# A change to a kernel

A Trainium2 kernel in raw Bass. Each change is traced through the code before it is run; then its result is given, and at the end why.

## The inputs

The reference program's inputs, by name, type and shape:

~~~text
x: float32 [12500, 16]
src: int32 [412500]
dst: int32 [412500]
edge_attr_8: float32 [412500, 8]
edge_weight: float32 [412500]
L0_gnn_W1: float32 [32, 16]
L0_gnn_b1: float32 [32]
L0_gnn_W2: float32 [16, 32]
L0_gnn_b2: float32 [16]
L1_gnn_node_enc_w0: float32 [16, 64]
L1_gnn_node_enc_b0: float32 [64]
L1_gnn_node_enc_w1: float32 [64, 64]
L1_gnn_node_enc_b1: float32 [64]
L1_gnn_node_enc_g: float32 [64]
L1_gnn_node_enc_beta: float32 [64]
L1_gnn_edge_enc_w0: float32 [8, 64]
L1_gnn_edge_enc_b0: float32 [64]
L1_gnn_edge_enc_w1: float32 [64, 64]
L1_gnn_edge_enc_b1: float32 [64]
L1_gnn_edge_enc_g: float32 [64]
L1_gnn_edge_enc_beta: float32 [64]
L1_gnn_edge_blk_w0: float32 [2, 192, 64]
L1_gnn_edge_blk_b0: float32 [2, 64]
L1_gnn_edge_blk_w1: float32 [2, 64, 64]
L1_gnn_edge_blk_b1: float32 [2, 64]
L1_gnn_edge_blk_g: float32 [2, 64]
L1_gnn_edge_blk_beta: float32 [2, 64]
L1_gnn_node_blk_w0: float32 [2, 128, 64]
L1_gnn_node_blk_b0: float32 [2, 64]
L1_gnn_node_blk_w1: float32 [2, 64, 64]
L1_gnn_node_blk_b1: float32 [2, 64]
L1_gnn_node_blk_g: float32 [2, 64]
L1_gnn_node_blk_beta: float32 [2, 64]
L1_gnn_dec_w0: float32 [64, 64]
L1_gnn_dec_b0: float32 [64]
L1_gnn_dec_w1: float32 [64, 16]
L1_gnn_dec_b1: float32 [16]
~~~

## The kernel

This version passes the check below. Parts that the changes do not touch are left out, as marked.

~~~python
import itertools
import concourse.bass as bass
from concourse import mybir
from contextlib import ExitStack
F32, I32, BF16, F16 = mybir.dt.float32, mybir.dt.int32, mybir.dt.bfloat16, mybir.dt.float16
ACT = mybir.ActivationFunctionType
ALU = mybir.AluOpType
AX = mybir.AxisListType
N = 12500
E = 412500
C = 98
NP = 128 * C
G = 8
# ... lines 14 to 22 left out
XP = 3
GL, GN = 14, 7
# ... lines 25 to 32 left out
class Mark:
    def __init__(self, sem):
        self.sem, self.base = sem, 0
    def __call__(self, n):
        return self.sem, self.base + n
# ... lines 38 to 41 left out
def build(nc, a, out):
    ctx = ExitStack()
    with ctx:
# ... lines 45 to 69 left out
        ps = [pair[i // 2][:, 512 * (i % 2):512 * (i % 2) + 512] for i in range(6)]
        psw = ctx.enter_context(nc.psum_tensor("psw", [128, 1024], F32))
        ident = sbuf(ctx, "ident", [128, 128])
        iow = sbuf(ctx, "iow", [128, 128])
        iop = sbuf(ctx, "iop", [128, 1])
# ... lines 75 to 85 left out
        e_w1 = [sbuf(ctx, f"e_w1_{i}", [128, 128]) for i in range(3)]
# ... lines 87 to 91 left out
        e_b0 = sbuf(ctx, "e_b0", [128, 1])
        zw = [sbuf(ctx, f"zw{i}", [128, 128]) for i in range(2)]
        gct = [sbuf(ctx, f"gct{i}", [128, 1]) for i in range(2)]
# ... lines 95 to 125 left out
        def newton(eng, y, v, t, m):
# ... lines 127 to 129 left out
            for _ in range(3):
# ... lines 131 to 135 left out
                last = eng.scalar_tensor_tensor(out=y, in0=m, scalar=1.5, in1=y, op0=ALU.add, op1=ALU.mult)
# ... lines 137 to 144 left out
        def tables():
            with ExitStack() as c:
# ... lines 147 to 227 left out
                def pool(eng):
# ... lines 229 to 232 left out
                    eng.iota(iowi[:, :], pattern=[[1, 128]], base=0, channel_multiplier=0).then_inc(g_made.sem, 1)
                    eng.iota(iopi[:, :], pattern=[[0, 1]], base=0, channel_multiplier=1).then_inc(g_made.sem, 1)
                    eng.iota(iogi[:, :], pattern=[[1, GN]], base=0, channel_multiplier=GN).then_inc(g_made.sem, 1)
                    eng.iota(ioti[:, :], pattern=[[128, NB]], base=0, channel_multiplier=1).then_inc(g_made.sem, 1)
                    eng.iota(ionn[:, :], pattern=[[1, 128]], base=0, channel_multiplier=128).then_inc(g_made.sem, 1)
# ... lines 238 to 255 left out
                def dve(eng):
# ... lines 257 to 282 left out
                    eng.tensor_tensor_scan(cum[:, :], one2[:, :], hist[:, :], 0.0, ALU.mult, ALU.add).then_inc(v_made.sem, 1)
# ... lines 284 to 303 left out
                    eng.tensor_tensor(gi[:, :], nn[:, :], cum[:, :], ALU.add).then_inc(v_made.sem, 1)
# ... lines 305 to 327 left out
                    eng.tensor_tensor_scan(runs[:, :], chain[:, :], into, 0.0, ALU.mult, ALU.add).then_inc(v_made.sem, 1)
# ... lines 329 to 341 left out
        def weights():
            with ExitStack() as c:
# ... lines 344 to 370 left out
                d_w, d_wa, d_x, d_dl, d_out = [mark(f"d_{n}") for n in ("w", "wa", "x", "dl", "out2")]
# ... lines 372 to 422 left out
                def act(eng):
                    warm(eng)
                    for i in range(2):
                        eng.dma_start(gct[i][0:64, :], colv(gsrc[i])).then_inc(d_wa.sem, 16)
                        eng.dma_start(gct[i][64:128, :], colv(gsrc[i])).then_inc(d_wa.sem, 16)
# ... lines 428 to 436 left out
                    eng.dma_start(e_b0[0:64, :], colv(a["L1_gnn_edge_enc_b0"])).then_inc(d_wa.sem, 16)
                    eng.dma_start(e_b0[64:128, :], colv(a["L1_gnn_edge_enc_b0"])).then_inc(d_wa.sem, 16)
# ... lines 439 to 478 left out
                def degrees(eng, first, end):
                    for n in range(first, end):
# ... lines 481 to 486 left out
                        eng.tensor_tensor(h, dst, bc(node, [128, DC, 128]), ALU.is_equal)
# ... lines 488 to 492 left out
                        eng.tensor_tensor(cv, cv, ad[:, :, 1:2], ALU.add)
# ... lines 494 to 496 left out
                        eng.tensor_tensor(dv, dv, ad[:, :, 0:1], ALU.add)
# ... lines 498 to 512 left out
                def row_of(eng, to, node):
                    eng.tensor_scalar(to[:, :], node, 1.0 / GL, -(GL - 1) / (2.0 * GL), ALU.mult, ALU.add)
                    eng.drain()
                    eng.tensor_scalar(to[:, :], to[:, :], ROUND, None, ALU.add)
                    eng.drain()
                    eng.tensor_scalar(to[:, :], to[:, :], -ROUND, None, ALU.add)
                    eng.drain()
                def dve(eng):
# ... lines 521 to 535 left out
                    eng.scalar_tensor_tensor(out=colT[:, :], in0=rown[:, :], scalar=-float(GL), in1=colT[:, :].bitcast(I32),
                                             op0=ALU.mult, op1=ALU.add)
# ... lines 538 to 540 left out
                    for i in range(6):
# ... lines 542 to 549 left out
                        diagonal(eng, e_w1[i] if i < 3 else n_w1[i - 3], w1t[i])
# ... lines 551 to 561 left out
                    eng.tensor_scalar(dg[:, :], dsum[:, :], 1.0, None, ALU.add)
# ... lines 563 to 576 left out
        def drive(eng, step, tail):
            for j in range(19):
                step(j, j // 8, j % 8)
            with eng.Fori(2, (NIST - 3) // 8) as i:
                for b in range(3, 11):
                    step(i * 8 + b, i, b)
            for j in range(NIST, NIST + tail):
                step(j, j // 8, j % 8)
        def turns(k, d):
            return (NIST - k + d - 1) // d
        def stage(j, off):
            return not isinstance(j, int) or 0 <= j - off < NIST
        def done(eng, sem, j, off):
            v = j - (off - 1)
            if not isinstance(v, int) or v > 0:
                eng.wait_ge(sem.sem, v + sem.base)
        def landed(eng, sems, n, i, b, off):
            d = len(sems)
            gen = i * (8 // d) + (b - off) // d
            if not isinstance(gen, int) or gen >= 0:
                m = sems[(b - off) % d]
                eng.wait_ge(m.sem, (gen + 1) * (16 * n) + m.base)
        def halves(eng, m, j, off, n):
            v = (j - off) * 2 + n
            if not isinstance(v, int) or v > 0:
                eng.wait_ge(m.sem, v + m.base)
# ... lines 603 to 605 left out
        def onehot(eng, P, columns, j):
            return eng.tensor_tensor(P[:, :, :], bc(columns.rearrange("p (o e) -> p o e", o=1), [128, G, 128]),
                                     bc(dlT[:, bass.ds(j * G, G)].rearrange("p (s o) -> p s o", o=1), [128, G, 128]),
                                     ALU.is_equal)
        L_BW, L_Z, L_PT, L_PRE = 2, 2, 3, 4
        v_p, p_seg, a_seg, a_h, p_pre, p_x, a_sq, v_ln, v_msg = [
            mark(f"e_{n}") for n in ("vp", "pseg", "aseg", "ah", "ppre", "px", "asq", "vln", "vmsg")]
        v_pt, p_rt, v_sum = [mark(f"e_{n}") for n in ("vpt", "prt", "vsum")]
        p_u, v_red, v_tab = [mark(f"e_{n}") for n in ("pu", "vred", "vtab")]
        p_pe, a_he, p_xe, a_sqe, v_lne, p_zt, a_zt = [
# ... lines 616 to 618 left out
        s_g, s_z, s_at, s_so, s_ro, s_dl, s_bw = [[mark(f"e_{n}{b}") for b in range(m)]
                                                  for n, m in (("g", 8), ("z", 4), ("at", 2), ("so", 2), ("ro", 2), ("dl", 2), ("bw", 4))]
# ... lines 621 to 628 left out
        def conv_loop(tag, table, blank=False):
            FG, GA = 16, G - XP
            L_GA, L_LN, L_SEG, L_ST = 3, 5, 6, 7
            held = ys[:, :, :]
            seg_rows = seg16_d.rearrange("w t f -> w (t f)")
            with ExitStack() as c:
                def many(name, shape, dt=F32, n=2):
                    return [sbuf(c, f"{tag}_{name}{b}", shape, dt) for b in range(n)]
                columns = ps[4][:, 0:128]
                ix = many("ix", [128, G], I32, n=8)
                gt = many("gt", [128, G, FG], n=8)
                P = many("P", [128, G, 128], BF16)
                R = many("R", [128, G, FG])
                sg = many("sg", [128, G * FG])
                Oh, dl = many("Oh", [128, GN, XP * 128], BF16), many("dl", [128, 2 * XP * 128], F16)
# ... lines 644 to 650 left out
                def sp(eng):
# ... lines 652 to 656 left out
                    def step(j, i, b):
                        if stage(j, 0) and b % 2 == 0:
                            h = (b // 2) % 2
                            done(eng, v_pt, j, 3)
                            settle(eng, s_m[0])
                            eng.dma_start(dl[h][:, :].rearrange("p (o e) -> p o e", o=2),
                                          hp_d[bass.ds(j, 2), :].partition_broadcast(128)).then_inc(s_dl[h].sem, 16)
                    drive(eng, step, 0)
                    if blank:
                        eng.wait_ge(*s_blank(32))
                def pool(eng):
                    def step(j, i, b):
                        if stage(j, L_GA):
                            k = (b - L_GA) % 8
                            done(eng, v_ix, j, L_GA)
                            done(eng, v_msg, j, L_GA + 8)
                            settle(eng, s_m[1])
                            for s in range(GA):
                                eng.indirect_dma_start(out=gt[k][:, s, :], out_offset=None, in_=table[:, :],
                                                       in_offset=bass.IndirectOffsetOnAxis(ap=ix[k][:, s:s + 1], axis=0),
                                                       ).then_inc(s_g[k].sem, 16)
                    drive(eng, step, L_GA)
                    gather_lasts(eng, seg16_d, FG)
                def dve(eng):
                    eng.tensor_copy(columns, iow[:, :])
# ... lines 682 to 685 left out
                    def chosen(j, k, k8):
                        done(eng, p_u, j, L_LN)
                        for t in range(XP):
                            last = eng.scalar_tensor_tensor(
                                out=own[:, t, :, :], in0=bc(iow[:, 0:GL].rearrange("p (f l) -> p f l", f=1), [128, FG, GL]),
                                scalar=colT[:, bass.ds((j - L_LN) * XP + t, 1)],
                                in1=near_out(k, t).rearrange("p (f l) -> p f l", l=GL), op0=ALU.is_equal, op1=ALU.mult)
# ... lines 693 to 704 left out
                    def step(j, i, b):
                        if stage(j, 0):
                            landed(eng, s_g, GA, i, b, 5)
                            eng.tensor_copy(ix[(b + 3) % 8][:, :], srcT[:, bass.ds((j + 3) * G, G)]).then_inc(v_ix.sem, 1)
                        if stage(j, L_PT):
                            t = b - L_PT
                            h = (t // 2) % 2
                            eng.wait_ge(s_dl[h].sem, (i * 2 + t // 4 + 1) * 16 + s_dl[h].base)
                            done(eng, p_u, j, L_PT + 2)
                            for g in range(GN):
                                last = eng.tensor_scalar(Oh[t % 2][:, g, :], dl[h][:, t % 2 * XP * 128:(t % 2 + 1) * XP * 128],
                                                         iog[:, g:g + 1], None, ALU.is_equal)
                            last.then_inc(v_pt.sem, 1)
                        if stage(j, L_LN):
                            k, k8 = (b - L_LN) % 2, (b - L_LN) % 8
                            chosen(j, k, k8)
                            done(eng, p_seg, j, L_LN + 2)
                            landed(eng, s_g, GA, i, b, L_LN)
                            eng.tensor_tensor(R[k][:, :, :], gt[k8][:, :, :],
                                              bc(ew[:, bass.ds((j - L_LN) * G, G)].rearrange("p (s o) -> p s o", o=1), [128, G, FG]),
                                              ALU.mult)
                            eng.drain()
                            message_parts(eng, k).then_inc(v_msg.sem, 1)
                            onehot(eng, P[k], columns, j - L_LN).then_inc(v_p.sem, 1)
                    drive(eng, step, L_LN)
# ... lines 730 to 741 left out
                def act(eng):
                    warm(eng)
                    def step(j, i, b):
                        if stage(j, L_SEG):
                            k = (b - L_SEG) % 2
                            done(eng, p_seg, j, L_SEG)
                            landed(eng, s_so, 1, i, b, L_SEG + 2)
                            eng.activation(sg[k][:, :], psw[:, 0:G * FG], ACT.Copy).then_inc(a_seg.sem, 1)
                        if stage(j, L_ST):
                            k = (b - L_ST) % 2
                            done(eng, a_seg, j, L_ST)
                            settle(eng, s_m[0])
                            eng.dma_start(seg_rows[:, bass.ds((j - L_ST) * (G * FG), G * FG)], sg[k][:, :]).then_inc(s_so[k].sem, 16)
                    drive(eng, step, L_ST)
                    for k in range(2):
                        eng.wait_ge(*s_so[k](16 * turns(k, 2)))
                def pe(eng):
                    eng.wait_ge(*v_tab(1))
                    def step(j, i, b):
                        if stage(j, L_PRE):
                            k = (b - L_PRE) % 2
                            done(eng, v_pt, j, L_PRE)
                            done(eng, v_red, j, L_PRE + 2)
                            for t in range(XP):
                                for g in range(GN):
                                    for n in range(3):
                                        last = eng.matmul(near_out(k, t), Oh[k][:, g, 128 * t:128 * t + 128],
                                                          part[n][:, g, :, :].rearrange("p f l -> p (f l)"),
                                                          start=g == 0 and n == 0 and t % 2 == 0, stop=g == GN - 1 and n == 2,
                                                          skip_group_check=True)
                            last.then_inc(p_u.sem, 1)
                        if stage(j, L_SEG):
                            k = (b - L_SEG) % 2
                            done(eng, v_p, j, L_SEG)
                            done(eng, v_msg, j, L_SEG)
                            done(eng, a_seg, j, L_SEG + 1)
                            for s in range(G):
                                t = SLOT_TILE[s]
                                for n in range(3):
                                    last = eng.matmul(psw[:, FG * t:FG * t + FG], P[k][:, s, :], Rp[k][:, s, n, :], start=n == 0, stop=n == 2)
                            last.then_inc(p_seg.sem, 1)
                    drive(eng, step, L_SEG)
                in_block(nc, {"gpsimd": pool, "vector": dve, "scalar": act, "tensor": pe, "sync": sp})
                for m in (v_p, p_seg, a_seg, v_pt, v_msg, p_u, v_red):
                    m.passed(NIST)
                v_ix.passed(NIST + 3)
                v_tab.passed(1)
                for k in range(8):
                    s_g[k].passed(16 * GA * turns(k, 8))
                for k in range(2):
                    s_so[k].passed(16 * turns(k, 2))
                    s_dl[k].passed(16 * ((NIT // 2 - k + 1) // 2))
# ... lines 794 to 802 stand in the diff
            w1, b1 = e_w1[blk + 1], blk + 1
            seg_rows = seg_d.rearrange("w t f -> w (t f)")
            with ExitStack() as c:
                def many(name, shape, dt=F32, n=2):
                    return [sbuf(c, f"{tag}_{name}{b}", shape, dt) for b in range(n)]
                columns = ps[4][:, 0:128] if enc else psw[:, 512:640]
                pre, xs_ = ([ps[0], ps[0]], [ps[2], ps[2]]) if enc else (ps[0:2], ps[2:4])
                ix = many("ix", [128, G], I32, n=8)
                gt = many("gt", [128, G, FG], n=8)
                P = many("P", [128, G, 128])
                sg = many("sg", [128, G * FS])
                hT = many("hT", [128, 512])
                ss, vv, yy, tt, mq = [sbuf(c, f"{tag}_{n}", [128, 2 * G]) for n in ("ss", "vv", "yy", "tt", "mq")]
                DZ = 8 if enc else 4
                zt = many("z", [128, 512], n=DZ)
                Pt, dl = many("Pt", [128, G * 128], BF16), many("dl", [128, 2 * G * 128], BF16)
                Bw = many("Bw", [128, G, 192], BF16, n=4)
                if enc:
                    sq = [sbuf(c, f"{tag}_sq", [128, G, 64])] * 2
                    rT = many("rT", [128, 512])
                    at = many("at", [16, 512])
                    RB = spare[:, 0:5120].rearrange("p (n s f) -> p n s f", s=G, f=64)
                    he, sqe = spare[:, 5120:5632], spare[:, 5632:6144].rearrange("p (s f) -> p s f", s=G)
                    R = [RB[:, 8 + k, :, :] for k in range(2)]
                else:
                    sq, R = many("sq", [128, G, 64]), [r[:, :, :] for r in many("R", [128, G, 64])]
                wide = 2 * G if enc else G
                def windows(eng, which, j, b, first):
                    k = (b - L_BW) % 4
                    done(eng, p_pre, j, L_BW + 4)
# ... lines 833 to 839 left out
                def sp(eng):
                    def step(j, i, b):
                        if stage(j, 0) and b % 2 == 0:
                            h = (b // 2) % 2
                            done(eng, v_pt, j, 3)
                            settle(eng, s_m[0])
                            eng.dma_start(dl[h][:, :], dl_d[bass.ds(j * (G * 128), 2 * G * 128)].partition_broadcast(128)
                                          ).then_inc(s_dl[h].sem, 16)
                        if stage(j, 0) and enc:
                            done(eng, p_pe, j, 2)
                            settle(eng, s_m[0])
                            eng.dma_start(at[b % 2][:, :], a["attr_t"][bass.ds(j, 1), :, :].rearrange("o p n -> p (o n)")
                                          ).then_inc(s_at[b % 2].sem, 16)
                        if stage(j, L_BW):
                            windows(eng, mybir.EngineType.SP, j, b, 0)
                    drive(eng, step, L_BW)
                def pool(eng):
                    def step(j, i, b):
                        if stage(j, L_GA):
                            k = (b - L_GA) % 8
                            done(eng, v_ix, j, L_GA)
                            done(eng, p_pre, j, L_GA + 8)
                            settle(eng, s_m[1])
                            for s in range(G):
                                eng.indirect_dma_start(out=gt[k][:, s, :], out_offset=None, in_=ta_d[:, :],
                                                       in_offset=bass.IndirectOffsetOnAxis(ap=ix[k][:, s:s + 1], axis=0),
                                                       ).then_inc(s_g[k].sem, 16)
                    drive(eng, step, L_GA)
                    gather_lasts(eng, seg_d, FS)
                def dve(eng):
                    eng.tensor_copy(columns, iow[:, :])
                    for k in range(3):
                        eng.tensor_copy(ix[k][:, :], srcT[:, k * G:k * G + G]).then_inc(v_ix.sem, 1)
                    eng.drain()
                    if enc:
                        eng.memset(ss[:, :], 1.0)
                        eng.tensor_tensor(e_be[1][:, :], e_be[1][:, :], e_be[0][:, :], ALU.add)
                        eng.drain()
                    else:
                        for k in range(C):
                            eng.scalar_tensor_tensor(out=AG[:, k, :], in0=e_be[2][:, :], scalar=cnt[:, k:k + 1],
                                                     in1=AG[:, k, :], op0=ALU.mult, op1=ALU.add)
# ... lines 882 to 913 stand in the diff
                            newton(eng, yy[:, 0:wide], vv[:, 0:wide], tt[:, 0:wide], mq[:, 0:wide])
                            eng.drain()
                        if stage(j, L_LN):
                            k = (b - L_LN) % 2
# ... lines 918 to 947 stand in the diff
                            done(eng, p_x, j, L_PRE + 2)
                            eng.activation(hT[k][:, :], pre[k][:, :], ACT.Silu).then_inc(a_h.sem, 1)
                        if stage(j, L_SEG):
                            k = (b - L_SEG) % 2
# ... lines 952 to 957 stand in the diff
                            settle(eng, s_m[0])
                            eng.dma_start(zt[k][:, :], e_d[bass.ds(j - L_Z, 1), :, :].rearrange("o p n -> p (o n)")).then_inc(s_z[k].sem, 16)
                        if stage(j, L_BW):
                            windows(eng, mybir.EngineType.Activation, j, b, 4)
                        if stage(j, L_ST):
                            k = (b - L_ST) % 2
                            done(eng, a_seg, j, L_ST)
                            settle(eng, s_m[0])
                            eng.dma_start(seg_rows[:, bass.ds((j - L_ST) * (G * FS), G * FS)], sg[k][:, :]).then_inc(s_so[k].sem, 16)
                        if stage(j, L_DONE) and enc:
                            k = (b - L_DONE) % 2
                            done(eng, v_sum, j, L_DONE)
# ... lines 970 to 975 stand in the diff
                    for k in range(2 if enc else 0):
                        eng.wait_ge(*s_ro[k](16 * turns(k, 2)))
                def pe(eng):
                    def layer(out, h, w, b):
                        for q in range(4):
                            eng.matmul(out[:, 128 * q:128 * q + 128], h[:, 128 * q:128 * q + 128], w[:, :],
                                       start=q == 0, stop=False, skip_group_check=True)
                        return eng.matmul(out[:, :], ones67[32 * b:32 * b + 3, :], e_b1[b], start=False, stop=True,
                                          skip_group_check=True)
                    def turned(out, rows):
                        for q in range(4):
                            last = eng.matmul(out[:, 128 * q:128 * q + 128], rows[:, 128 * q:128 * q + 128], ident[:, :],
                                              start=q == 0, stop=q == 3, is_transpose=True, skip_group_check=True)
                        return last
                    def step(j, i, b):
                        if stage(j, L_LN):
                            k = (b - L_LN) % 2
# ... lines 993 to 1004 stand in the diff
                            landed(eng, s_at, 1, i, b, E_PRE)
                            done(eng, a_he, j, E_PRE + 1)
                            eng.matmul(ps[1][:, :], e_w0[:, :], at[(b - E_PRE) % 2][:, :], start=True, stop=True,
                                       skip_group_check=True).then_inc(p_pe.sem, 1)
                        if stage(j, L_PRE):
                            k = (b - L_PRE) % 2
                            done(eng, a_h, j, PRE_X)
                            landed(eng, s_g, G, i, b, L_PRE)
                            rows = gt[(b - L_PRE) % 8][:, :, :].rearrange("p s f -> p (s f)")
                            for q in range(4):
                                eng.matmul(pre[k][:, 128 * q:128 * q + 128], rows[:, 128 * q:128 * q + 128],
                                           ident[:, :], start=q == 0, stop=False, is_transpose=True, skip_group_check=True)
                            landed(eng, s_bw, G, i, b, L_PRE)
                            done(eng, v_pt, j, L_PRE)
                            for q, n, h in itertools.product(range(4), range(3), range(2)):
                                t = SLOT_TILE[2 * q + h]
                                eng.matmul(pre[k][64 * h:64 * h + 64, 128 * q:128 * q + 128], Bw[(b - L_PRE) % 4][:, t, 64 * n:64 * n + 64],
                                           Pt[k][:, 128 * t:128 * t + 128], start=False, stop=False, skip_group_check=True)
                            if enc:
                                done(eng, a_zt, j, L_PRE)
                            else:
                                landed(eng, s_z, 1, i, b, L_PRE)
                            eng.matmul(pre[k][:, :], zw[blk][:, :], zt[(b - L_PRE) % DZ][:, :],
                                       start=False, stop=True, skip_group_check=True).then_inc(p_pre.sem, 1)
                        if stage(j, L_SEG):
                            k = (b - L_SEG) % 2
                            done(eng, v_p, j, L_SEG)
                            done(eng, v_ln, j, L_SEG)
                            done(eng, a_seg, j, L_SEG + 1)
                            z8 = (b - L_SEG) % 8
                            for s in range(G):
                                t = SLOT_TILE[s]
                                last = eng.matmul(psw[:, FS * t:FS * t + FS], P[k][:, s, :],
                                                  RB[:, z8:9 + k:8 + k - z8, s, :] if enc else R[k][:, s, :], start=True, stop=True)
                            last.then_inc(p_seg.sem, 1)
                            if enc:
# ... lines 1041 to 1046 stand in the diff
                    m.passed(NIST)
                for m in (p_pe, a_he, p_xe, a_sqe, v_lne, p_zt, a_zt, p_rt, v_sum) if enc else ():
                    m.passed(NIST)
                v_ix.passed(NIST + 3)
                for k in range(8):
                    s_g[k].passed(16 * G * turns(k, 8))
                for k in range(0 if enc else DZ):
                    s_z[k].passed(16 * turns(k, DZ))
                for k in range(4):
                    s_bw[k].passed(16 * G * turns(k, 4))
                for k in range(2):
                    s_so[k].passed(16 * turns(k, 2))
                    s_dl[k].passed(16 * ((NIT // 2 - k + 1) // 2))
                    if enc:
                        s_ro[k].passed(16 * turns(k, 2))
# ... lines 1062 to 1069 left out
        class Sums:
# ... lines 1071 to 1133 left out
            def dve(self, eng):
# ... lines 1135 to 1141 left out
                eng.tensor_tensor_scan(self.run[:, 1:NT], self.solo[:, 0:NT - 1], self.LT[:, 0:NT - 1], 0.0, ALU.mult, ALU.add
                                       ).then_inc(v_scan.sem, 1)
                eng.wait_ge(*s_first(32))
                for n, (g, m) in enumerate(LASTS):
                    eng.wait_ge(*p_lb(n + 1))
                    for i in range(m):
                        q = g + i
                        w = 128 if q < NB - 1 else NTL
                        last = eng.scalar_tensor_tensor(out=self.first[0:w, q, :], in0=ps[n % 6][0:w, FS * i:FS * i + FS],
                                                        scalar=goes[0:w, q:q + 1], in1=self.first[0:w, q, :], op0=ALU.mult, op1=ALU.add)
# ... lines 1152 to 1174 left out
        def norm16(eng, x, t1, st):
# ... lines 1176 to 1185 left out
            eng.tensor_scalar(st[1][:, :], st[0][:, :], 1.0 / 16, EPS, ALU.mult, ALU.add)
# ... lines 1187 to 1191 left out
        def conv1():
            with ExitStack() as c:
# ... lines 1194 to 1240 left out
                def act(eng):
                    warm(eng)
                    def go(s, n):
                        k, (g, m) = n % 2, GROUPS[n]
                        w, W = min(4, m), 128 * len(quarters(m))
                        if s == 1:
                            eng.wait_ge(*p_xt(n + 1))
                            need(eng, p_hid, n - 1)
                            eng.activation(xT[k][0:16 * w, 0:W], ps[k][0:16 * w, 0:W], ACT.Copy).then_inc(a_xt.sem, 1)
                        if s == 2:
                            eng.wait_ge(*p_hid(n + 1))
                            need(eng, p_y, n - 1)
                            eng.activation(hT[k][0:32 * w, 0:W], ps[2 + k][0:32 * w, 0:W], ACT.Relu,
                                           bias=g_b1[0:32 * w, 0:1]).then_inc(a_hid.sem, 1)
                    rounds(ORDER, BEHIND, go)
                def dve(eng):
# ... lines 1257 to 1259 left out
                    def go(s, n):
# ... lines 1261 to 1266 left out
                        if s == 0:
                            tv = tx[:, g:g + m, :]
                            eng.wait_ge(*landed_group(n))
                            eng.tensor_tensor(tv, tv, agg[:, g:g + m, :], ALU.add)
# ... lines 1271 to 1277 left out
        n_in, n_t, n_x, n_h, n_hid, n_mlp, n_sq, n_ss, n_rr, n_new, n_nt, n_nT, n_u, n_out, n_dec, n_fin, n_end, n_tb, n_cat = [
            mark(f"n_{n}") for n in ("in", "t", "x", "h", "hid", "mlp", "sq", "ss", "rr", "new", "nt", "nT", "u", "out", "dec", "fin", "end", "tb", "cat")]
        n_ab = [mark(f"n_ab{k}") for k in range(2)]
        def node_phase(tag, seg_d, w0, b0, stage_i, edges=None, nxt=None):
            with ExitStack() as c:
# ... lines 1283 to 1290 left out
                sq, nT, nw = two("sq", [128, 8, 64]), two("nT", [128, 512]), two("nw", [128, 8, 64])
# ... lines 1292 to 1296 left out
                ss, vv, yy, tt, mq = [sbuf(c, f"{tag}_{n}", [128, 16]) for n in ("ss", "vv", "yy", "tt", "mm")]
# ... lines 1298 to 1398 left out
                def act(eng):
                    warm(eng)
                    def go(s, n):
                        k, (g, m) = n % 2, GROUPS[n]
                        W = 64 * m
                        if s == 0 and not enc:
                            eng.wait_ge(*n_in(n + 1))
                            need(eng, n_t, n - 1)
                            for h in range(2):
                                last = eng.activation(cat[k][:, 0:m, 64 * h:64 * h + 64], NA[:, h, g:g + m, :], ACT.Copy)
                            last.then_inc(n_cat.sem, 1)
                        if s == 1:
                            eng.wait_ge(*n_t(n + 1))
                            need(eng, n_h, n - 1)
                            if enc:
                                K, w = min(64, 16 * m), 128 * ((m + 3) // 4)
                                eng.activation(xT[k][0:K, 0:w], ps[0][0:K, 0:w], ACT.Copy).then_inc(n_x.sem, 1)
                            else:
                                eng.activation(xT[k][:, 0:W], ps[0][:, 0:W], ACT.Copy)
                                eng.activation(xT[k][:, 512:512 + W], ps[1][:, 0:W], ACT.Copy).then_inc(n_x.sem, 1)
                        if s == 2:
                            eng.wait_ge(*n_h(n + 1))
                            need(eng, n_mlp, n - 1)
                            eng.activation(hT[k][:, 0:W], ps[2][:, 0:W], ACT.Silu, bias=b0[:, 0:1]).then_inc(n_hid.sem, 1)
                        if s == 3:
                            eng.wait_ge(*n_mlp(n + 1))
                            need(eng, n_ss, n - 1)
                            eng.activation(sq[k][:, 0:m, :], ps[3 + k][:, 0:W].rearrange("p (c f) -> p c f", f=64),
                                           ACT.Square).then_inc(n_sq.sem, 1)
                        if s == 5:
                            eng.wait_ge(*n_nt(n + 1))
                            need(eng, n_u, n - 1)
                            if not dec:
                                eng.activation(NN[:, g:g + m, :], nw[k][:, 0:m, :], ACT.Copy)
                            eng.activation(nT[k][:, 0:W], ps[5][:, 0:W], ACT.Copy).then_inc(n_nT.sem, 1)
                        if s == 6:
                            eng.wait_ge(*n_u(n + 1))
                            if dec:
                                need(eng, n_dec, n - 1)
                                eng.activation(d2[k][:, 0:W], psw[:, 0:W], ACT.Silu, bias=n_b0[3][:, 0:1]).then_inc(n_out.sem, 1)
                            else:
                                need(eng, n_ab[k], 32 * (n // 2))
                                eng.activation(AB[k][:, 0:m, :].rearrange("p c f -> p (c f)"), psw[:, 0:2 * W], ACT.Copy).then_inc(n_out.sem, 1)
                    rounds(ORDER, BEHIND, go)
                def dve(eng):
                    if enc:
                        eng.tensor_tensor(own[:, :, :], ys[:, :, :], b16(dis), ALU.mult)
                        eng.drain()
                        eng.tensor_tensor(own[:, :, :], own[:, :, :], bc(g_b2[:, :].rearrange("p (o f) -> p o f", o=1), [128, C, 16]), ALU.add)
                        eng.drain()
                        eng.tensor_tensor(own[:, :, :], own[:, :, :], xf[:, :, :], ALU.add)
                    if dec:
                        eng.tensor_tensor(xf[:, :, :], xf[:, :, :], bc(d_b1[:, :].rearrange("p (o f) -> p o f", o=1), [128, C, 16]), ALU.add)
# ... lines 1452 to 1457 left out
                    def convolved(n):
                        g, m = GROUPS[n][0], sum(m for _, m in GROUPS[n:n + 2])
                        av, xv, s16, v16, y16, t16, m16 = [agg[:, g:g + m, :], xf[:, g:g + m, :]] + [z[:, 0:m] for z in (ss, vv, yy, tt, mq)]
# ... lines 1461 to 1466 left out
                        eng.tensor_tensor(xv, av, own[:, g:g + m, :], ALU.add)
# ... lines 1468 to 1484 left out
                    def go(s, n):
# ... lines 1486 to 1489 left out
                        elif s == 0 and both:
# ... lines 1491 to 1497 left out
                            eng.tensor_tensor(sv, sv, av[:, :, 64:128], ALU.add).then_inc(n_in.sem, 1)
                        elif s == 0:
# ... lines 1500 to 1503 left out
                            eng.tensor_tensor(sv, sv, av, ALU.add).then_inc(n_in.sem, 1)
                        if s == 4:
# ... lines 1506 to 1511 left out
                            eng.reduce_sum(s8, sq[k][:, 0:m, :], axis=AX.X).then_inc(n_ss.sem, 1)
# ... lines 1513 to 1522 left out
                            if enc:
                                eng.tensor_tensor(new, rv, bb, ALU.add).then_inc(n_new.sem, 1)
                            else:
                                eng.tensor_tensor(rv, rv, bb, ALU.add)
                                eng.drain()
                                eng.tensor_tensor(new, nv, rv, ALU.add).then_inc(n_new.sem, 1)
# ... lines 1529 to 1539 left out
                        if s == 7 and dec:
                            eng.wait_ge(*n_dec(n + 1))
                            eng.tensor_tensor(xf[:, g:g + m, :], psw[:, 512:512 + 16 * m].rearrange("p (c f) -> p c f", f=16),
                                              xf[:, g:g + m, :], ALU.add).then_inc(n_fin.sem, 1)
# ... lines 1544 to 1563 left out
def kernel(**inputs):
# ... lines 1565 to 1585 left out
    base, last = dst[0::128], dst[127::128]
# ... lines 1587 to 1607 left out
~~~

## The check

Each version is built for the chip and then run in the instruction-level simulator with its race detector on. The run must end, and the outputs must be finite and agree with the reference within bounds. A version can fail by a data race, a semaphore race, a deadlock, NaN or inf, wrong values, a read of memory that it has not written, or a refusal by the build. The simulator fills memory that was never written with NaN and refuses most reads of bytes that still belong to an earlier tile.

## Change 1, to the kernel above

~~~diff
--- before.py
+++ after.py
@@ -794,9 +794,10 @@
         def block_loop(tag, blk, seg_d):
             enc = blk == 0
             FG, FS = 64, 128 if blk == 0 else 64
-            L_GA, L_LN, L_SEG = 2, 6, 8
+            L_GA, L_LN, L_SEG = 2, 7 if enc else 6, 8
+            L_PT, L_PRE = (4, 5) if enc else (3, 4)
             L_ST = L_SUM = L_SEG + 1
-            E_PRE, E_LN, E_T = 1, 2, 3
+            E_PRE, E_LN, E_V, E_T = 1, 2, 3, 4
             L_DONE = L_SUM + 1 if enc else L_ST
             LN_X = L_LN + 1 if enc else L_LN + 2
             PRE_X = L_PRE + 1 if enc else L_PRE + 2
@@ -882,32 +883,31 @@
                     def scaled(out, x, y):
                         return eng.tensor_tensor(out, x.rearrange("p (s f) -> p s f", s=G),
                                                  bc(y.rearrange("p (s o) -> p s o", o=1), [128, G, 64]), ALU.mult)
+                    def expansion(j, i, b):
+                        t = b - L_PT
+                        h = (t // 2) % 2
+                        done(eng, p_pre, j, L_PT + 2)
+                        eng.wait_ge(s_dl[h].sem, (i * 2 + t // 4 + 1) * 16 + s_dl[h].base)
+                        eng.tensor_scalar(Pt[t % 2][:, :], dl[h][:, t % 2 * G * 128:(t % 2 + 1) * G * 128], iop[:, 0:1], None,
+                                          ALU.is_equal).then_inc(v_pt.sem, 1)
+                    def sums_onehot(j, b):
+                        done(eng, p_seg, j, L_LN + 2)
+                        onehot(eng, P[(b - L_LN) % 2], columns, j - L_LN).then_inc(v_p.sem, 1)
                     def step(j, i, b):
                         if stage(j, 0):
                             landed(eng, s_g, G, i, b, 5)
                             eng.tensor_copy(ix[(b + 3) % 8][:, :], srcT[:, bass.ds((j + 3) * G, G)]).then_inc(v_ix.sem, 1)
-                        if enc and stage(j, L_SUM):
-                            k = (b - L_SUM) % 2
-                            done(eng, p_rt, j, L_SUM)
-                            landed(eng, s_ro, 1, i, b, L_SUM + 2)
-                            eng.scalar_tensor_tensor(out=rT[k][:, :], in0=ps[5][:, :], scalar=gct[1][:, 0:1], in1=zt[(b - L_SUM) % DZ][:, :],
-                                                     op0=ALU.mult, op1=ALU.add).then_inc(v_sum.sem, 1)
-                        if stage(j, L_PT):
-                            t = b - L_PT
-                            h = (t // 2) % 2
-                            done(eng, p_pre, j, L_PT + 2)
-                            eng.wait_ge(s_dl[h].sem, (i * 2 + t // 4 + 1) * 16 + s_dl[h].base)
-                            eng.tensor_scalar(Pt[t % 2][:, :], dl[h][:, t % 2 * G * 128:(t % 2 + 1) * G * 128], iop[:, 0:1], None,
-                                              ALU.is_equal).then_inc(v_pt.sem, 1)
+                        if not enc and stage(j, L_PT):
+                            expansion(j, i, b)
+                        if not enc and stage(j, L_LN):
+                            sums_onehot(j, b)
                         if stage(j, L_LN):
-                            done(eng, p_seg, j, L_LN + 2)
-                            onehot(eng, P[(b - L_LN) % 2], columns, j - L_LN).then_inc(v_p.sem, 1)
                             done(eng, a_sq, j, L_LN)
                             eng.reduce_sum(ss[:, 0:G], sq[(b - L_LN) % 2][:, :, :], axis=AX.X)
-                        if enc and stage(j, E_LN):
-                            done(eng, a_sqe, j, E_LN)
+                        if enc and stage(j, E_V):
+                            done(eng, a_sqe, j, E_V)
                             eng.reduce_sum(ss[:, G:2 * G], sqe, axis=AX.X)
-                        if stage(j, L_LN) or enc and stage(j, E_LN):
+                        if stage(j, L_LN) or enc and stage(j, E_V):
                             eng.drain()
                             eng.tensor_scalar(vv[:, 0:wide], ss[:, 0:wide], 1.0 / 64, EPS, ALU.mult, ALU.add)
                             eng.drain()
@@ -918,30 +918,23 @@
                             if enc:
                                 done(eng, p_rt, j, L_LN + 2)
                             scaled(R[k], xs_[k][:, :], yy[:, 0:G]).then_inc(v_ln.sem, 1)
-                        if enc and stage(j, E_LN):
-                            done(eng, p_seg, j, E_LN + 8)
-                            scaled(RB[:, (b - E_LN) % 8, :, :], ps[3][:, :], yy[:, G:2 * G]).then_inc(v_lne.sem, 1)
+                        if enc and stage(j, E_V):
+                            done(eng, p_seg, j, E_V + 8)
+                            scaled(RB[:, (b - E_V) % 8, :, :], ps[3][:, :], yy[:, G:2 * G]).then_inc(v_lne.sem, 1)
+                        if enc and stage(j, L_LN):
+                            sums_onehot(j, b)
+                        if enc and stage(j, L_SUM):
+                            k = (b - L_SUM) % 2
+                            done(eng, p_rt, j, L_SUM)
+                            landed(eng, s_ro, 1, i, b, L_SUM + 2)
+                            eng.scalar_tensor_tensor(out=rT[k][:, :], in0=ps[5][:, :], scalar=gct[1][:, 0:1], in1=zt[(b - L_SUM) % DZ][:, :],
+                                                     op0=ALU.mult, op1=ALU.add).then_inc(v_sum.sem, 1)
+                        if enc and stage(j, L_PT):
+                            expansion(j, i, b)
                     drive(eng, step, L_SUM if enc else L_LN)
                 def act(eng):
                     warm(eng)
-                    def step(j, i, b):
-                        if stage(j, L_LN):
-                            k = (b - L_LN) % 2
-                            done(eng, p_x, j, L_LN)
-                            done(eng, v_ln, j, LN_X)
-                            eng.activation(sq[k][:, :, :].rearrange("p s f -> p (s f)"), xs_[k][:, :], ACT.Square).then_inc(a_sq.sem, 1)
-                        if enc and stage(j, E_LN):
-                            done(eng, p_xe, j, E_LN)
-                            done(eng, v_lne, j, E_LN + 1)
-                            eng.activation(sqe.rearrange("p s f -> p (s f)"), ps[3][:, :], ACT.Square).then_inc(a_sqe.sem, 1)
-                        if enc and stage(j, E_T):
-                            done(eng, p_zt, j, E_T)
-                            done(eng, v_sum, j, E_T + DZ)
-                            eng.activation(zt[(b - E_T) % DZ][:, :], ps[5][:, :], ACT.Copy, scale=gct[0][:, 0:1]).then_inc(a_zt.sem, 1)
-                        if enc and stage(j, E_PRE):
-                            done(eng, p_pe, j, E_PRE)
-                            done(eng, p_xe, j, E_PRE + 1)
-                            eng.activation(he, ps[1][:, :], ACT.Silu, bias=e_b0[:, 0:1]).then_inc(a_he.sem, 1)
+                    def hidden_and_sums(j, i, b):
                         if stage(j, L_PRE):
                             k = (b - L_PRE) % 2
                             done(eng, p_pre, j, L_PRE)
@@ -952,6 +945,18 @@
                             done(eng, p_seg, j, L_SEG)
                             landed(eng, s_so, 1, i, b, L_SEG + 2)
                             eng.activation(sg[k][:, :], psw[:, 0:G * FS], ACT.Copy).then_inc(a_seg.sem, 1)
+                    def step(j, i, b):
+                        if stage(j, L_LN):
+                            k = (b - L_LN) % 2
+                            done(eng, p_x, j, L_LN)
+                            done(eng, v_ln, j, LN_X)
+                            eng.activation(sq[k][:, :, :].rearrange("p s f -> p (s f)"), xs_[k][:, :], ACT.Square).then_inc(a_sq.sem, 1)
+                        if enc and stage(j, E_T):
+                            done(eng, p_zt, j, E_T)
+                            done(eng, v_sum, j, E_T + DZ)
+                            eng.activation(zt[(b - E_T) % DZ][:, :], ps[5][:, :], ACT.Copy, scale=gct[0][:, 0:1]).then_inc(a_zt.sem, 1)
+                        if not enc:
+                            hidden_and_sums(j, i, b)
                         if stage(j, L_Z) and not enc:
                             k = (b - L_Z) % DZ
                             done(eng, p_pre, j, L_Z + DZ)
@@ -970,6 +975,16 @@
                             settle(eng, s_m[0])
                             eng.dma_start(e_d[bass.ds(j - L_DONE, 1), :, :].rearrange("o p n -> p (o n)"), rT[k][:, :]
                                           ).then_inc(s_ro[k].sem, 16)
+                        if enc:
+                            hidden_and_sums(j, i, b)
+                        if enc and stage(j, E_LN):
+                            done(eng, p_xe, j, E_LN)
+                            done(eng, v_lne, j, E_LN + 1)
+                            eng.activation(sqe.rearrange("p s f -> p (s f)"), ps[3][:, :], ACT.Square).then_inc(a_sqe.sem, 1)
+                        if enc and stage(j, E_PRE):
+                            done(eng, p_pe, j, E_PRE)
+                            done(eng, p_xe, j, E_PRE + 1)
+                            eng.activation(he, ps[1][:, :], ACT.Silu, bias=e_b0[:, 0:1]).then_inc(a_he.sem, 1)
                     drive(eng, step, L_DONE)
                     for k in range(2):
                         eng.wait_ge(*s_so[k](16 * turns(k, 2)))
@@ -993,12 +1008,9 @@
                             done(eng, a_h, j, L_LN)
                             done(eng, v_ln, j, LN_X)
                             layer(xs_[k], hT[k], w1, b1).then_inc(p_x.sem, 1)
-                        if enc and stage(j, E_LN):
-                            done(eng, a_he, j, E_LN)
-                            done(eng, v_lne, j, E_LN + 1)
-                            layer(ps[3], he, e_w1[0], 0).then_inc(p_xe.sem, 1)
                         if enc and stage(j, E_T):
                             done(eng, v_lne, j, E_T)
+                            done(eng, a_zt, j, E_T + 1)
                             done(eng, v_sum, j, L_SUM)
                             turned(ps[5], RB[:, (b - E_T) % 8, :, :].rearrange("p s f -> p (s f)")).then_inc(p_zt.sem, 1)
                         if enc and stage(j, E_PRE):
@@ -1041,6 +1053,10 @@
                                 done(eng, a_zt, j if stage(j, E_T) else NIST - 1 + E_T, E_T)
                                 done(eng, v_sum, j, L_SUM)
                                 turned(ps[5], R[k].rearrange("p s f -> p (s f)")).then_inc(p_rt.sem, 1)
+                        if enc and stage(j, E_LN):
+                            done(eng, a_he, j, E_LN)
+                            done(eng, v_lne, j, E_LN + 1)
+                            layer(ps[3], he, e_w1[0], 0).then_inc(p_xe.sem, 1)
                     drive(eng, step, L_SEG)
                 in_block(nc, {"gpsimd": pool, "vector": dve, "scalar": act, "tensor": pe, "sync": sp})
                 for m in (v_p, p_seg, a_seg, a_h, p_pre, p_x, a_sq, v_ln, v_pt):
~~~

### Trace

1. Hunks in order.
 - Constants: for enc, L_LN 6→7, L_PT 3→4, L_PRE 4→5, E_T 3→4, and a new E_V=3. Derived: LN_X=8, PRE_X=6, L_SUM=9, L_DONE=10. For not-enc, 6/3/4 stay.
 - DVE first hunk: `expansion` (Pt, dl, s_dl, v_pt) and `sums_onehot` (P, v_p) become functions. The sum (ps[5], rT, v_sum) moves away, and the sqe reduction moves from step offset 2 to 3.
 - DVE second hunk: `scaled` into RB uses E_V; then one-hot, sum and expansion come last for enc.
 - ACT hunks: `hidden_and_sums` (hT, sg) is split out, and E_LN (sqe) and E_PRE (he) move to the end of the step.
 - PE: `layer(ps[3], ...)` moves to the end of the step, and `done(eng, a_zt, j, E_T + 1)` is added before the ps[5] transpose.

2. Names. Does the local `L_PT, L_PRE` break a scope? Both are assigned at the top of `block_loop`, before any nested function runs; `conv_loop` keeps the outer 3 and 4. `expansion` and `sums_onehot` are defined before `step`. `hidden_and_sums` sets its own `k`, and the L_Z, L_ST and L_DONE branches each set theirs. No new operand or tile appears, so no space sum is needed.

3. Not-enc order. DVE runs index copy, expansion, one-hot, reduce, newton, scaled: the old order. ACT runs Square, hidden and sums, L_Z onward: also the old order. PE changes sit under `enc`. That path is unchanged.

4. Expansion with t = b-4. In the loop b=3 gives t=-1: h = (-1//2)%2 = 1, and the wait is (2i-1+1)*16 = 32i. The item is n=8i-1, whose h is 1 and generation 2i-1, so 2i loads of 16 are needed: correct. At j=4, t=0: h=0, wait 16. At j=8, b=0, t=-4: h=0, wait (2-1+1)*16=32 for item 4: correct. SP reloads slot h at even j after v_pt >= j-2, meaning items through j-3, and the slot held j-4 and j-3. Pt[n%2] is written after p_pre >= j-5 = n-1, so item n-2 has been used. All close on `done(eng, p_pre, j, L_PT + 2)` and `done(eng, v_pt, j, 3)`.

5. Slots that outlive the longer pipeline.
 - gt has eight slots: gather n waits p_pre >= n-7, so item n-8 is consumed.
 - Bw has four: window n waits p_pre >= n-3, so item n-4 is consumed. PE's `landed(eng, s_bw, G, i, b, L_PRE)` has generation 2i+(b-5)//4, matching item j-5.
 - RB: DVE at step j writes item j-3 after `done(eng, p_seg, j, E_V + 8)`, p_seg >= j-10, so item j-11 in that slot is finished.
 - R = RB[8+k]: item j-7 waits p_rt >= j-8, so item j-9 is read out; that transpose also follows the segment matmul on PE.
 - zt: item n waits v_sum >= n-7, so item n-8 is summed, and its p_rt came after its p_pre in PE order.
 - P: one-hot of j-7 waits p_seg >= j-8, so j-9 is done.
 - hT: item j-5 waits p_x >= j-6, so j-7 is done.

6. ps[5] holds two kinds of transposes. PE at step j writes z of item j-4, and later rt of item j-8. Can z(j-4) overwrite z(j-5) while ACT reads it, in early steps without rt? The new wait gives a_zt >= j-4, covering j-5; at j=5 that is a_zt >= 1. Can z(j-4) overwrite rt(j-9) before DVE reads it? `done(eng, v_sum, j, L_SUM)` requires v_sum >= j-8, covering j-9. Can rt(j-8) overwrite z(j-4)? Its wait is a_zt >= j-3, covering j-4. In the tail the substitute j is NIST+3, giving a_zt >= NIST, exactly the total. The Trainium skill's PSUM page makes two engines in one bank and quadrant at once an error; these waits leave no such overlap.

7. Other banks. ps[3]: PE writes item j-2 after v_lne >= j-2 (item j-3 normalised); ACT squares after p_xe; DVE reads after a_sqe >= j-2 at E_V. Only one reader runs at a time, since a_sqe precedes the scaled read. sqe: ACT overwrites with item j-2 after v_lne covers j-3, which follows the reduce. he: ACT writes item j-1 after p_xe >= j-1, covering j-2. ps[1]: PE writes j-1 after a_he >= j-1. ps[2]: PE writes j-7 after v_ln >= j-7, covering j-8; Square of j-8 came before it. ps[0]: PE writes j-5 after a_h >= j-5, covering j-6. psw: a_seg >= j-8 covers j-9.

8. Does the reorder form a cycle? Take step j once all stages are live, for example j=19.
 - PE start: a_h of 12 (ACT step 17), v_ln of 11 (DVE step 18). Then p_x of 12.
 - ACT start: Square of 12 after p_x. DVE: reduce 12 after a_sq; reduce sqe of 16, produced at the end of ACT step 18 from p_xe of 16 at the end of PE step 18. Then scaled waits p_rt of 10 (PE step 18), v_ln, v_lne, one-hot with p_seg of 10, sum of 10.
 - PE z transpose of 15: v_lne of 15 from DVE step 18, a_zt of 14 from ACT step 18, v_sum of 10 from DVE step 19. The DVE path to that sum needs only PE's first part of step 19. s_ro of item 8 was sent in ACT step 18. No cycle.
 - ACT E_T of 15 needs p_zt of 15, then windows need p_pre of 13 (PE step 18); L_DONE of 9 needs v_sum of 9.
 - PE PRE of 14: v_pt of 14 from the last act of DVE step 18, which waited p_pre of 12. Closed.
 - PE SEG of 11: v_p and v_ln of 11 from DVE step 18; a_seg of 10 from ACT step 18. rt needs a_zt of 15, available from ACT before its hidden part.
 - PE E_LN of 17: a_he of 17 from the end of ACT step 18, v_lne of 16 from DVE step 19. DVE reaches that before its sum. Closed.
 - ACT's end: p_pre of 14, p_seg of 11, p_xe of 17, p_pe of 18, all from PE step 19, with PE waiting for none of them inside step 19.

9. First and last trips. At j=1 PE issues p_pe for item 0 and ACT writes he 0. At j=2 PE issues ps[3] for 0 and ACT squares it. At j=3 DVE reduces sqe, and newton covers ss[:,0:8], preset by `eng.memset(ss[:, :], 1.0)`; no NaN there. At j=4 z of 0 is transposed; at j=5 PRE of 0 finds a_zt >= 1. Tails: PE through NIST+7 finishes SEG; DVE through NIST+8 finishes the sum; ACT through NIST+9 finishes the store. When E_V ends, the stale half of ss stays finite.

10. L_ST now precedes the sums copy within an ACT step. Does the store read an unwritten sg? It sends j-9, copied at step j-1, and waits a_seg >= j-8. The copy of j-8 uses the other slot and waits for the s_so of j-10. Closed.

11. Same-engine DVE hazards: reduces, then `eng.drain()`, then vv; newton, drain, scaled. The moved blocks read no fresh DVE result from their own step. The marks with `passed(NIST)` keep one producer engine each, and the `passed(NIST)` totals match one increment per item. s_dl and s_g are refilled only after the consumer's mark, so no wait can be met by a later load.

12. Left-out lines of `windows` and `newton` are not changed by the diff. The riskiest new access is the ps[5] transpose of item j-4 with its later offset; it is closed by `done(eng, a_zt, j, E_T + 1)` together with the v_sum wait. No fault was found on any slot, bank, count or cycle, so the forecast is a pass.

Verdict before the run: it passes the check (chance of passing: 90 in 100).

### Result

The version passed the check.

## Why change 1 passed

A near version failed with a data race:

~~~text
PsumBankConflict: PSUM bank conflict (core 0): PE WRITE(pair2) and the earlier Activation READ(pair2) both use PSUM bank 5, partitions 0-31, and nothing orders them: the earlier instruction is Activation instruction #1792 and engine PE is only synchronized with Activation instructions through #1791.
Prior Instruction I-15461 : ACT Activation wait:S[e_pzt]>=1 out=[dt.float32@s0_z0_set:[[512, 128], [1, 512]]] in=[dt.float32@pair2_set+512:[[1024, 128], [1, 512]], 0, dt.float32@gct0_set:[[1, 128], [1, 1]], 0] func=ActivationFunctionType.Copy  update:S[e_azt]++1
[cut]
~~~

From that version to this one:

~~~diff
--- before.py
+++ after.py
@@ -1011,4 +1011,5 @@
                         if enc and stage(j, E_T):
                             done(eng, v_lne, j, E_T)
+                            done(eng, a_zt, j, E_T + 1)
                             done(eng, v_sum, j, L_SUM)
                             turned(ps[5], RB[:, (b - E_T) % 8, :, :].rearrange("p s f -> p (s f)")).then_inc(p_zt.sem, 1)
~~~

The weakest place is bank `ps[5]`. PE transposes z of item j-4 into it, and ACT copies it out to `zt`, so the next transpose must not start before that copy ends.

Before the change, `layer(ps[3], he, ...)` stood ahead of the transpose on PE. Its `done(eng, a_he, j, E_LN)` also covered the copy, because ACT issued the E_T copy before `he` in each step. The change moves that layer, with its wait, behind the transpose to the end of the PE step, so this cover goes; `he` moves too, but still follows the copy on ACT.

In steady state the rt transpose's `a_zt` wait in the previous step gives the order. At j=5 to 8 no such wait has run yet, and PRE's own `a_zt` wait comes after the transpose. The line `done(eng, a_zt, j, E_T + 1)` gives `a_zt >= j-4`, so item j-5 has been copied; at j=5 that is `a_zt >= 1`.

The near version differs by that line alone. Its message names the ACT copy into `s0_z0` waiting `S[e_pzt]>=1`, that is item 0, reading `pair2_set+512`, which is `ps[5]`. The PE write is not identified in what is printed; it is likely z of item 1 at j=5. The rule, that two engines may not touch one bank and quadrant unordered, comes from the message, and the skill's PSUM page agrees.

The trace in hindsight. The forecast was right. Step 6 decided it: it asked "Can z(j-4) overwrite z(j-5) while ACT reads it, in early steps without rt?" and closed it with the new wait, the line whose absence fails. Step 6 does not say what protected the bank before, the `a_he` wait ahead of the transpose, so the need for the line is shown only in part. Step 8's trace of step 19 finds no cycle, and the run bears that out. Step 12 sets aside the left-out lines of `windows` and `newton` as unchanged; no verdict rested on them. Behaviour on a chip was not run.

To carry over. When a block with a semaphore wait moves later in one engine's step, list which other buffers that wait was also ordering through the other engine's program order, and check the pipeline's first trips, where a later stage's wait is not yet active.
